# A change to a kernel

A Trainium2 kernel in raw Bass. Each change is traced through the code before it is run; then its result is given, and at the end why.

## The inputs

From the reference program:

~~~python
kernel_name = 'mk_gnn_preln_d2_gnn_r32_1e99b1'
~~~

The reference program's inputs, by name, type and shape:

~~~text
x: float32 [50000, 128]
src: int32 [25000]
dst: int32 [25000]
L0_gnn_W0: float32 [128, 128]
L0_gnn_b0: float32 [128]
L0_gnn_cw0: float32 [4]
L0_gnn_cb0: float32 [1]
L0_gnn_a0: float32 [1]
L0_gnn_g0: float32 [128]
L0_gnn_be0: float32 [128]
L0_gnn_blank0: float32 [128]
L0_gnn_W1: float32 [128, 128]
L0_gnn_b1: float32 [128]
L0_gnn_cw1: float32 [4]
L0_gnn_cb1: float32 [1]
L0_gnn_a1: float32 [1]
L0_gnn_g1: float32 [128]
L0_gnn_be1: float32 [128]
L0_gnn_blank1: float32 [128]
L1_gnn_W_msg: float32 [128, 128]
L1_gnn_b_msg: float32 [128]
L1_gnn_W_ih: float32 [384, 128]
L1_gnn_W_hh: float32 [384, 128]
L1_gnn_b_ih: float32 [384]
L1_gnn_b_hh: float32 [384]
~~~

## The kernel

This version passes the check below. Parts that the changes do not touch are left out, as marked.

~~~python
from contextlib import ExitStack
import concourse.bass as bass
from concourse import mybir
F32 = mybir.dt.float32
BF16 = mybir.dt.bfloat16
I32 = mybir.dt.int32
ALU = mybir.AluOpType
ACT = mybir.ActivationFunctionType
AX = mybir.AxisListType
P = 128
N, D, E = 50000, 128, 25000
LO, HI = 128, 392
NPAD = LO * HI
EC = 196
EPAD = P * EC
EREM = E - (P - 1) * EC
RT = 8
NCH = NPAD // (P * RT)
LASTP = (N - (NCH - 1) * P * RT) // RT
EQ = EC // NCH
JG = 14
NG = EC // JG
JC = 7
NC = EC // JC
CR = 4
CW = 512
NACT = EPAD // CW
LK0 = 120
SO0 = 126
XR = 4
HR = 4
SR = 4
AR = 3
RR = 4
OR = 3
SW = P
IDW = D + 4
LNEPS = 1e-5
BNEPS = 1e-5
STEPS = 5
FAR = 1 << 20
class Steps:
    def __init__(self, eng, sem):
        self.eng, self.sem, self.base, self.n = eng, sem, 0, 0
    def mark(self, ins):
        ins.then_inc(self.sem, 1)
        self.n += 1
    def here(self):
        return self.base + self.n
    def wait(self):
        self.eng.wait_ge(self.sem, self.here())
def table_rows(nc, st, pos, inner, tile):
    st.mark(nc.vector.tensor_scalar(inner, pos, P - 1, 2, ALU.bitwise_and, ALU.logical_shift_left))
    st.mark(nc.vector.tensor_scalar(tile, pos, 7, CW // P - 1, ALU.logical_shift_right, ALU.bitwise_and))
    st.wait()
    st.mark(nc.vector.tensor_tensor(inner, inner, tile, ALU.add))
    st.mark(nc.vector.tensor_scalar(pos, pos, 65536 - CW, None, ALU.bitwise_and))
    st.wait()
    st.mark(nc.vector.tensor_tensor(pos, pos, inner, ALU.add))
    st.wait()
def build(nc, x, src, dst, conv, gru, out):
    ctx = ExitStack()
    early = ExitStack()
    def sb(name, shape, dt=F32, c=early):
        return c.enter_context(nc.sbuf_tensor(name, shape, dt))
    def pb(name, shape, dt=F32, c=ctx):
        return c.enter_context(nc.psum_tensor(name, shape, dt))
    def sem(name):
        return ctx.enter_context(nc.semaphore(name))
    in_stage = []
    def stage_sem(name):
        in_stage.append(nc.alloc_semaphore(name=name))
        return in_stage[-1]
    def retire():
        nc.clear_and_free_semaphores(in_stage)
        nc.all_engine_barrier()
        in_stage.clear()
    def dram(name, shape, dt=F32):
        return nc.dram_tensor(name, shape, dt).ap()
    h_tab = [dram("h0_tab", (NPAD, D)), dram("h1_tab", (NPAD, D))]
    o_tab = [dram("o0_tab", (NPAD, D)), dram("o1_tab", (NPAD, D))]
    x2_tab = dram("x2_tab", (NPAD, IDW))
    ht_tab = dram("ht_tab", (D, NPAD))
    hn_tab = dram("hn_tab", (D, EPAD))
    msg_tab = [dram(f"msg{i}_tab", (NPAD, D)) for i in range(3)]
    first_tab = dram("first_tab", (NPAD, D))
    node_tab = dram("node_tab", (NPAD, 2), I32)
    sort_tab = dram("sort_tab", (EPAD, 2), I32)
    with ctx:
        ident = sb("ident", [P, P], F32, ctx)
        row0 = sb("row0", [P, P], F32, ctx)
        iota_p = sb("iota_p", [P, 1], F32, ctx)
        iota_w = sb("iota_w", [P, HI], F32, ctx)
        identb = sb("identb", [P, P], BF16)
        ones = sb("ones", [P, P])
        ones_last = sb("ones_last", [P, P])
        later = sb("later", [P, P])
        epsc = sb("epsc", [P, 1])
        edge_src = sb("edge_src", [P, EC + 3], I32)
        gat_src = sb("gat_src", [P, EC + 3], I32)
        edge_dst = sb("edge_dst", [P, EC + 4], I32)
        same1 = sb("same1", [P, EC + 2], I32)
        same2 = sb("same2", [P, EC], I32)
        put_idx = sb("put_idx", [P, EC], I32)
        src_at = sb("src_at", [P, EC], I32)
        dst_at = sb("dst_at", [P, EC], I32)
        occ = sb("occ", [P, EC])
        look = sb("look", [P, EC, 2], I32)
        pair = sb("pair", [P, EC, 2], I32)
        sort_at = sb("sort_at", [P, EC], I32)
        node_pos = sb("node_pos", [P, HI], I32)
        s_ms = sem("s1_memset")
        s_io = sem("s1_iota")
        s_src = sem("s1_sources")
        s_par = sem("s1_parameters")
        s_dst = sem("s1_destinations")
        s_dv = sem("s1_dve")
        s_dig = sem("s1_digits")
        s_xin = [sem(f"s1_x{i}") for i in range(XR + 1)]
        s_st = sem("s1_stats")
        s_mv = sem("s1_mv")
        s_root = sem("s1_root")
        s_rec = sem("s1_rec")
        s_cols = sem("s1_cols")
        s_rows = sem("s1_rows")
        s_hout = [sem("s1_h0"), sem("s1_h1")]
        s_low = sem("s1_low")
        s_hot = sem("s1_hot")
# ... lines 129 to 134 stand in the diff
        s_look = sem("s1_look")
        s_red = sem("s1_red")
        s_blw = sem("s1_blank_w")
        s_pbl = sem("s1_blank_product")
        s_bp = sem("s1_blank_row")
        s_bo = sem("s1_blank_o")
        s_fill = sem("s1_fill")
        blank_o = [sb("blank_o0", [P, D]), sb("blank_o1", [P, D])]
        blank_p = [sb("blank_p0", [P, D]), sb("blank_p1", [P, D])]
        cwb = [sb(f"cwb{i}", [P, 4]) for i in range(2)]
        cbb = [sb(f"cbb{i}", [P, 1]) for i in range(2)]
        ab = [sb(f"ab{i}", [P, 1]) for i in range(2)]
        gb = [sb(f"gb{i}", [P, D]) for i in range(2)]
        beb = [sb(f"beb{i}", [P, D]) for i in range(2)]
        filled = [sb("o_blank0", [P, RT * D]), sb("o_blank1", [P, RT * D])]
        cnt_lo = sb("cnt_lo", [P, EQ, HI])
        c1 = ExitStack()
        with c1:
            iw_i = sb("iw_i", [P, HI], I32, c1)
            ip_i = sb("ip_i", [P, 1], I32, c1)
            wt = [sb(f"wt{i}", [P, D], F32, c1) for i in range(2)]
            bb = [sb(f"bb{i}", [P, D], F32, c1) for i in range(2)]
            blc = [sb(f"blc{i}", [P, 1], F32, c1) for i in range(2)]
            blw = [sb(f"blw{i}", [P, P], F32, c1) for i in range(2)]
            dstf = sb("dstf", [P, EC + 4], F32, c1)
            tmpf = sb("tmpf", [P, EC], F32, c1)
            tmpg = sb("tmpg", [P, EC], F32, c1)
            xb = [sb(f"xb{i}", [P, RT, D], F32, c1) for i in range(XR + 1)]
            hb = [sb(f"hb{i}", [P, RT, D], F32, c1) for i in range(2)]
            stats = sb("stats", [P, RT, 6], F32, c1)
            mv = sb("mv", [P, 2, RT, 2], F32, c1)
            root = sb("root", [P, 2, RT], F32, c1)
            cols = sb("ln_cols", [P, 2, 2, RT], F32, c1)
            lof = sb("lof", [P, EC], F32, c1)
            hif = sb("hif", [P, EC], F32, c1)
            lo_i = sb("lo_i", [P, EC], I32, c1)
            hi_i = sb("hi_i", [P, EC], I32, c1)
            hot_lo = sb("hot_lo", [P, HR, EQ, P], BF16, c1)
# ... lines 173 to 181 stand in the diff
            def x_buf(i):
                return XR if i == NCH - 1 else i % XR
            @block.sync
            def _(sp):
                m = (P - 1) * EC
                last = (NCH - 1) * P * RT
                xf = x[0:last, :].rearrange("(c p t) f -> c p t f", p=P, t=RT)
                of = o_tab[0].rearrange("(c p t) f -> c p (t f)", p=P, t=RT)
                def edges(t, s, o, done):
                    for ins in (sp.dma_start(t[0:P - 1, o:o + EC], s[0:m].rearrange("(p j) -> p j", j=EC)),
                                sp.dma_start(t[P - 1:P, o:o + EREM], s[m:E].rearrange("(p j) -> p j", p=1)),
                                sp.dma_start(t[0:P - 2, o + EC:o + EC + 3],
                                             s[EC:m].rearrange("(p j) -> p j", j=EC)[:, 0:3]),
                                sp.dma_start(t[P - 2:P - 1, o + EC:o + EC + 3],
                                             s[m:m + 3].rearrange("(p j) -> p j", p=1))):
                        ins.then_inc(done, 16)
                def load(i):
                    if i >= XR:
                        sp.wait_ge(s_rows, RT * (i - XR + 1))
                    sp.dma_start(xb[x_buf(i)][:], xf[i]).then_inc(s_xin[x_buf(i)], 16)
                sp.wait_ge(s_ms, 1)
                edges(edge_src, src, 0, s_src)
                load(0)
                for i in range(2):
                    W, b, cw, cb, a, g, be, bl = conv[i]
                    sp.dma_start(wt[i][:], W).then_inc(s_par, 16)
                    sp.dma_start(blc[i][:], bl.rearrange("(p o) -> p o", o=1)).then_inc(s_par, 16)
                    for t, v in ((bb[i], b), (cwb[i], cw), (cbb[i], cb)):
                        sp.dma_start(t[:], v.partition_broadcast(P)).then_inc(s_par, 16)
                load(1)
                load(2)
                sp.wait_ge(s_ms, 2)
                edges(edge_dst, dst, 1, s_dst)
                sp.dma_start(edge_dst[1:P, 0:1], dst[0:m].rearrange("(p j) -> p j", j=EC)[:, EC - 1:EC],
                             allow_slow_non_contiguous=True).then_inc(s_dst, 16)
                for i in range(2):
                    W, b, cw, cb, a, g, be, bl = conv[i]
                    for t, v in ((ab[i], a), (gb[i], g), (beb[i], be)):
                        sp.dma_start(t[:], v.partition_broadcast(P)).then_inc(s_dst, 16)
                load(3)
                sp.wait_ge(s_ms, 3)
                sp.dma_start(xb[XR][0:LASTP], x[last:N, :].rearrange("(p t) f -> p t f", t=RT)).then_inc(s_xin[XR], 16)
                sp.wait_ge(s_bo, 1)
                for i in range(NCH):
                    if XR <= i < NCH - 1:
                        load(i)
                    sp.dma_start(of[i], filled[0][:]).then_inc(s_fill, 16)
                sp.wait_ge(s_fill, 16 * NCH)
            @block.gpsimd
            def _(pool):
                nc.gpsimd.memset(edge_src[:], NPAD).then_inc(s_ms, 1)
                nc.gpsimd.iota(iw_i[:], [[1, HI]], base=0, channel_multiplier=0).then_inc(s_io, 1)
                nc.gpsimd.iota(ip_i[:], [[1, 1]], base=0, channel_multiplier=1).then_inc(s_io, 1)
                nc.gpsimd.memset(edge_dst[:], -1).then_inc(s_ms, 1)
                nc.gpsimd.memset(xb[XR][:], 0.0).then_inc(s_ms, 1)
                pool.wait_ge(s_dig, 1)
                for i in range(NCH):
                    if i >= HR:
                        pool.wait_ge(s_red, EQ * (i - HR + 1))
                    for q in range(EQ):
                        j = EQ * i + q
                        nc.gpsimd.tensor_scalar(hot_hi[:, i % HR, q, :], iota_w[:], hif[:, j:j + 1], None,
                                                ALU.is_equal).then_inc(s_hot, 1)
            @block.vector
            def _(dve):
                st = Steps(dve, s_dv)
                def ones_of_low(i):
                    if i >= HR:
                        dve.wait_ge(s_cnt, EQ * (i - HR + 1))
                    nc.vector.tensor_tensor(hot_lo[:, i % HR], iota_w[:, 0:P].unsqueeze(1).to_broadcast([P, EQ, P]),
                                            lof[:, EQ * i:EQ * (i + 1)].unsqueeze(2).to_broadcast([P, EQ, P]),
                                            ALU.is_equal).then_inc(s_low, 1)
                def mask(i):
                    dve.wait_ge(s_same, i + 1)
                    if i >= 2:
                        dve.wait_ge(s_look, EQ * (i - 1))
                    nc.vector.tensor_tensor(same[:, i % 2], psE[:], later[:].unsqueeze(1).to_broadcast([P, EQ, P]),
                                            ALU.mult).then_inc(s_mask, 1)
                def reduce(j):
                    i, q = j // EQ, j % EQ
                    dve.wait_ge(s_look, j + 1)
                    if j >= 2:
                        dve.wait_ge(s_red, j - 1)
                    nc.vector.tensor_tensor_reduce(
                        out=junk[:, j % 2], in0=psL[q][:], in1=hot_hi[:, i % HR, q, :], scale=1.0, scalar=0.0,
                        op0=ALU.mult, op1=ALU.add, accum_out=occ[:, j:j + 1]).then_inc(s_red, 1)
                def row_stats(i, t0, t1):
                    if t0 == 0:
                        dve.wait_ge(s_xin[x_buf(i)], 16 * (i // XR + 1 if i < NCH - 1 else 1))
                        if i:
                            dve.wait_ge(s_mv, RT * i)
                    for t in range(t0, t1):
                        nc.vector.bn_stats(stats[:, t, :], xb[x_buf(i)][:, t, :]).then_inc(s_st, 1)
                def moments(i):
                    if i >= 2:
                        dve.wait_ge(s_cols, i - 1)
                    for t in range(RT):
                        dve.wait_ge(s_st, RT * i + t + 1)
                        nc.vector.bn_aggr(mv[:, i % 2, t, :], stats[:, t, :]).then_inc(s_mv, 1)
                def columns(i):
                    dve.wait_ge(s_root, i + 1)
                    if i >= 2:
                        dve.wait_ge(s_rows, RT * (i - 1))
                    nc.vector.reciprocal(cols[:, i % 2, 0, :], root[:, i % 2, :]).then_inc(s_rec, 1)
                    dve.wait_ge(s_rec, i + 1)
                    nc.vector.scalar_tensor_tensor(cols[:, i % 2, 1, :], mv[:, i % 2, :, 0], -1.0, cols[:, i % 2, 0, :],
                                                   ALU.mult, ALU.mult).then_inc(s_cols, 1)
                def blank_rows():
                    for i in range(2):
                        st.mark(nc.vector.tensor_scalar(blank_o[i][:], blank_p[i][:], cwb[i][:, 0:1], cbb[i][:, 0:1],
                                                        ALU.mult, ALU.add))
                    for m in range(1, 4):
                        st.wait()
                        for i in range(2):
                            st.mark(nc.vector.scalar_tensor_tensor(blank_o[i][:], blank_p[i][:], cwb[i][:, m:m + 1],
                                                                   blank_o[i][:], ALU.mult, ALU.add))
                    st.wait()
                    for i in range(2):
                        st.mark(nc.vector.tensor_copy(filled[i][:].rearrange("p (t f) -> p t f", f=D),
                                                      blank_o[i][:].unsqueeze(1).to_broadcast([P, RT, D])))
                    st.wait()
                    dve.sem_inc(s_bo, 1)
                def edge_indices():
                    dve.wait_ge(s_dst, 16 * 11)
                    st.mark(nc.vector.tensor_copy(dstf[:], edge_dst[:]))
                    for at, e in ((src_at, edge_src[:, 0:EC]), (dst_at, edge_dst[:, 1:EC + 1])):
                        st.wait()
                        st.mark(nc.vector.tensor_scalar(at[:], e, LO - 1, None, ALU.bitwise_and))
                        st.mark(nc.vector.tensor_scalar(sort_at[:], e, 7, None, ALU.logical_shift_right))
                        st.wait()
                        st.mark(nc.vector.tensor_copy(tmpf[:], at[:]))
                        st.mark(nc.vector.tensor_copy(tmpg[:], sort_at[:]))
                        st.wait()
                        st.mark(nc.vector.tensor_scalar(tmpf[:], tmpf[:], float(HI), None, ALU.mult))
                        st.wait()
                        st.mark(nc.vector.tensor_tensor(tmpf[:], tmpf[:], tmpg[:], ALU.add))
                        st.wait()
                        st.mark(nc.vector.tensor_scalar(at[:], tmpf[:], float(NPAD - 1), None, ALU.min))
                    st.wait()
                    st.mark(nc.vector.tensor_scalar(gat_src[:], edge_src[:], float(N), None, ALU.min))
                    st.mark(nc.vector.tensor_tensor(same1[:], dstf[:, 1:EC + 3], dstf[:, 2:EC + 4], ALU.is_equal))
                    st.mark(nc.vector.tensor_tensor(same2[:], dstf[:, 1:EC + 1], dstf[:, 3:EC + 3], ALU.is_equal))
                    st.mark(nc.vector.tensor_tensor(tmpf[:], dstf[:, 1:EC + 1], dstf[:, 0:EC], ALU.is_equal))
                    st.mark(nc.vector.tensor_scalar(tmpg[:], dstf[:, 1:EC + 1], 0.0, None, ALU.is_lt))
                    st.wait()
                    st.mark(nc.vector.tensor_tensor(tmpf[:], tmpf[:], tmpg[:], ALU.add))
                    st.wait()
                    st.mark(nc.vector.scalar_tensor_tensor(put_idx[:], tmpf[:], float(FAR), dstf[:, 1:EC + 1],
                                                           ALU.mult, ALU.add))
                    st.wait()
                dve.wait_ge(s_io, 2)
                st.mark(nc.vector.tensor_copy(iota_w[:], iw_i[:]))
# ... lines 334 to 340 stand in the diff
                st.mark(nc.vector.tensor_scalar(ident[:], iota_w[:, 0:P], iota_p[:, 0:1], None, ALU.is_equal))
                st.mark(nc.vector.tensor_scalar(row0[:], ones[:], iota_p[:, 0:1], 0.0, ALU.mult, ALU.is_equal))
                st.mark(nc.vector.tensor_scalar(ones_last[:], ones[:], iota_p[:, 0:1], float(LASTP),
                                                ALU.mult, ALU.is_lt))
                dve.wait_ge(s_src, 16 * 4)
                st.mark(nc.vector.tensor_scalar(lo_i[:], edge_src[:, 0:EC], LO - 1, None, ALU.bitwise_and))
                st.mark(nc.vector.tensor_scalar(hi_i[:], edge_src[:, 0:EC], 7, None, ALU.logical_shift_right))
                st.wait()
                st.mark(nc.vector.tensor_copy(hif[:], hi_i[:]))
                st.mark(nc.vector.tensor_copy(lof[:], lo_i[:]))
                st.wait()
                dve.sem_inc(s_dig, 1)
                for i in range(3):
                    ones_of_low(i)
                mask(0)
                for i in range(NCH):
                    for q in range(EQ):
                        if i == 0 and q == 2:
                            dve.wait_ge(s_par, 16 * 10)
                            for n in range(2):
                                nc.vector.tensor_scalar(blw[n][:], ones[:], blc[n][:, 0:1], None, ALU.mult
                                                        ).then_inc(s_blw, 1)
                        if i == 0 and q == 3:
                            dve.wait_ge(s_pbl, 2)
                            for n in range(2):
                                nc.vector.tensor_tensor(blank_p[n][:], psL[3][:, P * n:P * (n + 1)], bb[n][:], ALU.add
                                                        ).then_inc(s_bp, 1)
                            dve.wait_ge(s_bp, 2)
                            blank_rows()
                        reduce(EQ * i + q)
                        if q == 0 and i + 3 < NCH:
                            ones_of_low(i + 3)
                        if q == 1 and i:
                            columns(i - 1)
                        if q == 2 and i + 1 < NCH:
                            mask(i + 1)
                        row_stats(i, 2 * q, 2 * q + 2)
                    moments(i)
                    if i == 3:
                        edge_indices()
                columns(NCH - 1)
                dve.wait_ge(s_red, EC)
            @block.tensor
            def _(pe):
                def turned(i):
                    pe.wait_ge(s_low, i + 1)
# ... lines 387 to 402 stand in the diff
                pairs(0)
                for i in range(NCH):
                    if i + 2 < NCH:
                        turned(i + 2)
                    for q in range(EQ):
                        j = EQ * i + q
                        if q == 2 and i + 1 < NCH:
                            pairs(i + 1)
                        if i == 0 and q == 2:
                            pe.wait_ge(s_blw, 2)
                            for n in range(2):
                                nc.tensor.matmul(psL[3][:, P * n:P * (n + 1)], blw[n][:], wt[n][:], start=True, stop=True
# ... lines 415 to 430 stand in the diff
            def _(act):
                hf = h_tab[0].rearrange("(c p t) f -> c p (t f)", p=P, t=RT)
                def kept(i):
# ... lines 434 to 445 stand in the diff
                        act.wait_ge(s_rec, i - 1)
                    nc.scalar.activation(root[:, i % 2], mv[:, i % 2, :, 1], ACT.Sqrt, bias=epsc[:, 0:1]
                                         ).then_inc(s_root, 1)
                def rows(i, t0, t1):
                    if t0 == 0:
                        act.wait_ge(s_cols, i + 1)
                        if i >= 2:
                            act.wait_ge(s_hout[i % 2], 16 * (i // 2))
                    for t in range(t0, t1):
                        nc.scalar.activation(hb[i % 2][:, t, :], xb[x_buf(i)][:, t, :], ACT.Relu,
                                             bias=cols[:, i % 2, 1, t:t + 1], scale=cols[:, i % 2, 0, t:t + 1]
                                             ).then_inc(s_rows, 1)
                    if t1 == RT:
# ... lines 459 to 472 stand in the diff
                act.wait_ge(s_hout[1], 16 * (NCH // 2))
        node_look = sb("node_look", [P, HI, 2], I32)
        pay0 = sb("pay0", [P, EC, 2], I32)
        def ranks(c, psL, psH):
            s_dv3 = stage_sem("rk_dve")
            s_pe3 = stage_sem("rk_pe")
            s_out3 = stage_sem("rk_out")
            s_read = stage_sem("rk_read")
            has = sb("has", [P, HI], F32, c)
            ones_w = sb("ones_w", [P, HI], F32, c)
            upto_hi = sb("upto_hi", [P, 2, HI], F32, c)
            rank = sb("rank", [P, 2, HI], F32, c)
            late = sb("late", [P, HI], F32, c)
            row_p = sb("row_p", [P, HI], I32, c)
            row_t = sb("row_t", [P, HI], I32, c)
            ps = [t[:, 512 * h:512 * h + HI] for t in (psL, psH) for h in range(2)]
            def vector(dve):
                st = Steps(dve, s_dv3)
                st.mark(nc.vector.tensor_scalar(has[:], cnt_lo[:, 0], 0.0, None, ALU.is_gt))
                st.mark(nc.vector.memset(ones_w[:], 1.0))
                st.mark(nc.vector.memset(pay0[:, :, 0], 0))
                st.mark(nc.vector.memset(pay0[:, :, 1], -FAR))
                st.mark(nc.vector.tensor_scalar(late[:], iota_w[:], float(LO), iota_p[:, 0:1], ALU.mult, ALU.add))
                st.wait()
                dve.wait_ge(s_pe3, 4)
                for q in range(2):
                    st.mark(nc.vector.tensor_tensor_scan(upto_hi[:, q], ones_w[:], ps[2 * q], 0.0,
                                                         ALU.mult, ALU.add))
                    st.wait()
                    st.mark(nc.vector.tensor_tensor(rank[:, q], upto_hi[:, q], ps[2 * q], ALU.subtract))
                    st.wait()
                    st.mark(nc.vector.tensor_tensor(rank[:, q], rank[:, q], ps[2 * q + 1], ALU.add))
                    st.wait()
                dve.sem_inc(s_read, 1)
                st.mark(nc.vector.tensor_tensor(late[:], late[:], rank[:, 1], ALU.subtract))
                st.wait()
                st.mark(nc.vector.tensor_scalar(late[:], late[:], upto_hi[:, 1, HI - 1:HI], None, ALU.add))
                st.wait()
                st.mark(nc.vector.tensor_tensor(rank[:, 1], rank[:, 1], late[:], ALU.subtract))
                st.wait()
                st.mark(nc.vector.tensor_tensor(rank[:, 1], rank[:, 1], has[:], ALU.mult))
                st.wait()
                st.mark(nc.vector.tensor_tensor(rank[:, 1], rank[:, 1], late[:], ALU.add))
                st.wait()
                st.mark(nc.vector.tensor_scalar(late[:], rank[:, 1], float(EPAD), float(-NPAD), ALU.is_ge, ALU.mult))
                st.wait()
                st.mark(nc.vector.tensor_scalar(rank[:, 1], rank[:, 1], float(EPAD), None, ALU.add))
                st.wait()
                st.mark(nc.vector.tensor_tensor(rank[:, 1], rank[:, 1], late[:], ALU.add))
                st.wait()
                st.mark(nc.vector.tensor_copy(node_look[:, :, 0], rank[:, 0]))
                st.mark(nc.vector.tensor_copy(node_look[:, :, 1], rank[:, 1]))
                st.mark(nc.vector.tensor_copy(node_pos[:], rank[:, 1]))
                st.wait()
                table_rows(nc, st, node_pos[:], row_p[:], row_t[:])
            def tensor(pe):
                pe.wait_ge(s_dv3, 1)
                for q, m in enumerate((cnt_lo[:, 0], has[:])):
                    nc.tensor.matmul(ps[2 * q], ones[:], m, start=True, stop=True).then_inc(s_pe3, 1)
                    nc.tensor.matmul(ps[2 * q + 1], later[:], m, start=True, stop=True).then_inc(s_pe3, 1)
            def sync(sp):
                sp.wait_ge(s_dv3, 5)
                sp.dma_start(sort_tab.rearrange("(p j) w -> p j w", j=EC), pay0[:]).then_inc(s_out3, 16)
                sp.wait_ge(s_dv3, 22)
                sp.dma_start(node_tab.rearrange("(p j) w -> p j w", j=HI), node_look[:]).then_inc(s_out3, 16)
            return vector, tensor, sync, s_read, s_out3
        def columns_done(eng, s_done, count):
            for par in range(2):
                n = sum(1 for j in range(count) if j // JG % 2 == par)
                if n:
                    eng.wait_ge(s_done[par], 16 * n)
        def pool_columns(pool, s_done, table, idx, cols, j0, j1, scatter):
            for j in range(j0, j1):
# ... lines 546 to 549 left out
                if scatter:
                    ins = pool.indirect_dma_start(table, at, cols[:, j, :], None, bounds_check=EPAD - 1,
                                                  oob_is_err=False)
                else:
                    ins = pool.indirect_dma_start(cols[:, j, :], None, table, at)
                ins.then_inc(s_done[i % 2], 16)
        def convolve(layer, c, banks, bank_read):
# ... lines 557 to 575 left out
            V = [[sb(f"{n}V{i}{m}", [P, JC * D], F32, c) for m in range(4)] for i in range(2)]
            ob = [sb(f"{n}ob{i}", [P, JC, D], F32, c) for i in range(OR)]
            cwi = [sb(f"{n}cwi{m}", [P, P], F32, c) for m in range(4)]
            HW = JC * D // 2
            psS, psL, psH, psW = banks
            psO = psW[:].rearrange("p (h n) -> p h n", h=2)
            S1, L2, H2 = (t[:, 0:JC * D].rearrange("p (j f) -> p j f", f=D) for t in (psS, psL, psH))
            ms1 = psS[:, JC * D:JC * D + JC].bitcast(I32)
            ms2 = psL[:, JC * D:JC * D + JC].bitcast(I32)
# ... lines 585 to 626 left out
            def scalar(act):
                bl = blank_p[layer][:].unsqueeze(1)
                def blank_first(i):
                    if i >= 0:
                        act.wait_ge(s_used, i + 1)
                    nc.scalar.activation(S1, bl.to_broadcast([P, JC, D]), ACT.Copy).then_inc(s_f1, 1)
                    j = JC * i + 2 if i >= 0 else 0
                    nc.scalar.activation(ms1, same1[:, j:j + JC], ACT.Copy).then_inc(s_f1, 1)
                def halo(i):
# ... lines 636 to 642 left out
                    nc.scalar.activation(M[i % CR][:, 0:1, :], before, ACT.Copy).then_inc(s_halo, 1)
                    if i:
# ... lines 645 to 647 left out
                        for t in (low, high):
                            nc.scalar.activation(t[i % 2][:, 0:2, :], t[1 - i % 2][:, JC:JC + 2, :], ACT.Copy
                                                 ).then_inc(s_pairs, 1)
                def blank_second(i):
# ... lines 652 to 655 left out
                    nc.scalar.activation(L2, bl.to_broadcast([P, JC, D]), ACT.Copy).then_inc(s_f2, 1)
                    nc.scalar.activation(H2, bl.to_broadcast([P, JC, D]), ACT.Copy).then_inc(s_f2, 1)
                    nc.scalar.activation(ms2, same2[:, JC * i:JC * (i + 1)], ACT.Copy).then_inc(s_f2, 1)
# ... lines 659 to 723 left out
            def tensor(pe):
                pe.wait_ge(s_wt, 4)
                for i in range(NC):
# ... lines 727 to 729 left out
                    for h in range(2):
                        for m in range(4):
                            ins = nc.tensor.matmul(psO[:, h, 0:HW], cwi[m][:], V[i % 2][m][:, HW * h:HW * (h + 1)],
                                                   start=m == 0, stop=m == 3)
                    ins.then_inc(s_mix, 1)
            return vector, tensor, scalar, gpsimd, sync, filled_up, scattered, low + high + M, V[0] + V[1]
        def statistics(layer, c, banks, table, idx, cols, j0, j1, scatter):
# ... lines 737 to 803 left out
            def tensor(pe):
                for i in range(NCH):
                    w = ones_last if i == NCH - 1 else ones
                    for t, s, ps in ((ob[i % SR], s_u, psU), (sq[i % 2], s_q, psQ)):
                        pe.wait_ge(s, i + 1)
                        for q in range(2):
                            ins = nc.tensor.matmul(ps, w[:], t[:, 512 * q:512 * (q + 1)],
                                                   start=i == 0 and q == 0, stop=i == NCH - 1 and q == 1,
                                                   skip_group_check=True)
                    ins.then_inc(s_pe, 1)
# ... lines 814 to 816 left out
        def apply0(c, banks, spare, first_in):
# ... lines 818 to 823 left out
            s_look = [stage_sem("ap_look0"), stage_sem("ap_look1")]
# ... lines 825 to 846 left out
            def gpsimd(pool):
                pool_columns(pool, s_look, node_tab, src_at, look, LK0, EC, False)
# ... lines 849 to 851 left out
            def scalar(act):
                for i in range(NCH):
# ... lines 854 to 857 left out
                    nc.scalar.activation(ps[i % 2], ob[k][:], ACT.Copy).then_inc(s_o, 1)
# ... lines 859 to 865 left out
            def vector(dve):
# ... lines 867 to 869 left out
                def slots():
                    st4 = Steps(dve, s_dv4)
                    def do(ins):
                        st4.mark(ins)
                        st4.wait()
                    first_in(dve)
                    columns_done(dve, s_look, EC - LK0)
# ... lines 877 to 900 left out
        def apply1(c, banks, spare, small, first_in):
# ... lines 902 to 932 left out
            psT, psM = (t[:].rearrange("p (t f) -> p t f", f=D) for t in banks[0:2])
            halves = (slice(0, RT // 2), slice(RT // 2, RT))
            fv = first_tab.rearrange("(p j) f -> p j f", j=HI)
# ... lines 936 to 957 left out
            def scalar(act):
# ... lines 959 to 964 left out
                def state_rows(i):
# ... lines 966 to 969 left out
                    for t in range(RT):
                        nc.scalar.activation(hrow[i % 2][:, t, :], r[:, t, 0:D], ACT.Identity, bias=r[:, t, D + 2:D + 3],
                                             scale=r[:, t, D + 1:D + 2]).then_inc(s_hrow, 1)
                def states(i):
                    if i >= 2:
                        act.wait_ge(s_pm, 2 * (i - 1))
                    for h in range(2):
                        act.wait_ge(s_tr, RT * i + RT // 2 * (h + 1))
                        nc.scalar.activation(hT[i % 2][:, halves[h], :], psT[:, halves[h], :], ACT.Relu).then_inc(s_hT, 1)
                def messages(i):
                    if i >= MR:
                        act.wait_ge(s_mst[i % MR], 32 * (i // MR))
                    for h in range(2):
                        act.wait_ge(s_pm, 2 * i + h + 1)
                        nc.scalar.activation(mrow[2 * (i % MR) + h], psM[:, halves[h], :], ACT.Copy).then_inc(s_mo, 1)
# ... lines 985 to 988 left out
                for i in range(NCH + 4):
                    if i < NCH:
# ... lines 991 to 994 left out
                        nc.scalar.activation(ps[i % 2], ob[k][:], ACT.Copy).then_inc(s_o, 1)
# ... lines 996 to 1005 left out
            def tensor(pe):
                def transposes(i):
                    if i:
                        pe.wait_ge(s_hT, 2 * i)
                    for t in range(RT):
                        pe.wait_ge(s_hrow, RT * i + t + 1)
                        nc.tensor.transpose(psT[:, t, :], hrow[i % 2][:, t, :], ident[:]).then_inc(s_tr, 1)
                def messages(i):
                    for h in range(2):
# ... lines 1015 to 1017 left out
                        nc.tensor.matmul(psM[:, halves[h], :], row0[:], b1[:], start=True, stop=False,
                                         skip_group_check=True)
                        for t in range(RT // 2 * h, RT // 2 * (h + 1)):
                            ins = nc.tensor.matmul(psM[:, t, :], hT[i % 2][:, t, :], w1[:], start=False, stop=True,
                                                   skip_group_check=True)
                        ins.then_inc(s_pm, 1)
# ... lines 1024 to 1091 left out
        def psum_pairs(c, name):
            return [pb(f"{name}{i}", [P, 2 * 512], F32, c) for i in range(4)]
# ... lines 1094 to 1181 left out
        TPC = CW // P
# ... lines 1183 to 1206 left out
        with c5:
# ... lines 1208 to 1218 left out
            psT = [pb(f"i_psT{i}", [P, TPC, P], F32, c5) for i in range(2)]
            psHN = [pb(f"i_psHN{i}", [P, CW], F32, c5) for i in range(2)]
            psR = [pb(f"i_psR{i}", [P, CW], F32, c5) for i in range(2)]
            psZ = pb("i_psZ", [P, CW], F32, c5)
            psM1 = pb("i_psNext", [P, TPC, D], F32, c5)
# ... lines 1224 to 1226 left out
            def _(sp):
# ... lines 1228 to 1232 left out
                for ins in loads:
                    ins.then_inc(s_w, 16)
# ... lines 1235 to 1271 left out
            def _(dve):
                st = Steps(dve, s_dv)
                def do(ins):
                    st.mark(ins)
# ... lines 1276 to 1333 left out
            def _(act):
                def rows(i):
# ... lines 1336 to 1338 left out
                    for t in range(TPC):
                        r = xb[i % XR][:, 1, t, :]
                        nc.scalar.activation(rb[i % 2][:, 1, t, :], r[:, 0:D], ACT.Identity, bias=r[:, D + 2:D + 3],
                                             scale=r[:, D + 1:D + 2]).then_inc(s_relu, 1)
                def states(j):
# ... lines 1344 to 1347 left out
                    for h in range(2):
                        act.wait_ge(s_tr, 2 * TPC * j + TPC * (h + 1))
                        nc.scalar.activation(hT[j % 2][:, h], psT[h][:].rearrange("f t p -> f (t p)"), ACT.Relu
# ... lines 1351 to 1372 left out
            def _(pe):
# ... lines 1374 to 1377 left out
                def transposes(i):
                    for h in range(2):
# ... lines 1380 to 1382 left out
                        for t in range(TPC):
                            nc.tensor.transpose(psT[h][:, t, :], rb[i % 2][:, h, t, :], ident[:]).then_inc(s_tr, 1)
# ... lines 1385 to 1395 left out
                def next_messages(j):
# ... lines 1397 to 1401 left out
                    for t in range(TPC):
                        ins = nc.tensor.matmul(psM1[:, t, :], hnew[j % 2][:, P * t:P * (t + 1)], wmsg[:],
                                               start=True, stop=True)
                    ins.then_inc(s_pm1, 1)
# ... lines 1406 to 1415 left out
        hst_n, mst_n, x2_n, count = [], [], [], [[0, 0, 0], [0, 0, 0]]
        for k, (s, h, i) in enumerate(JOBS):
            n = count[k % 2]
# ... lines 1419 to 1475 left out
        with c6:
# ... lines 1477 to 1494 left out
            psHN = [pb(f"r_psHN{i}", [P, CW], F32, c6) for i in range(2)]
            psR = pb("r_psR", [P, CW], F32, c6)
            psZ = pb("r_psZ", [P, CW], F32, c6)
            psI = pb("r_psI", [P, CW], F32, c6)
            psM = pb("r_psM", [P, TPC, D], F32, c6)
            psS = [pb(f"r_psS{i}", [P, TQ, SW], F32, c6) for i in range(2)]
# ... lines 1501 to 1515 left out
            def _(sp):
# ... lines 1517 to 1605 left out
                for par in range(2):
                    sp.wait_ge(s_ost[par], 16 * ((len(TABLE) + 1 - par) // 2))
                    sp.wait_ge(s_hst[par], 16 * count[par][0])
                    sp.wait_ge(s_mst[par], 16 * count[par][1])
# ... lines 1610 to 1645 left out
            def _(pe):
                def finish(k):
# ... lines 1648 to 1650 left out
                    for t in range(TPC):
                        if last(k):
                            ins = nc.tensor.transpose(psM[:, t, :], hnew[k % 2][:, P * t:P * (t + 1)], ident[:])
                        else:
                            ins = nc.tensor.matmul(psM[:, t, :], hnew[k % 2][:, P * t:P * (t + 1)], wmsg[:],
                                                   start=True, stop=True)
                    ins.then_inc(s_pm, 1)
# ... lines 1658 to 1693 left out
                def state_part(k, g, ps):
                    edges = JOBS[k][1]
                    ins = nc.tensor.matmul(ps, whh[:, g * D:(g + 1) * D], hin[k % 3][:], start=True, stop=not edges)
                    if not edges:
                        ins.then_inc((s_pr, s_pz)[g], 1)
# ... lines 1699 to 1774 left out
            def _(act):
# ... lines 1776 to 1789 left out
                def select(g):
# ... lines 1791 to 1799 left out
                    nc.scalar.activation(sel[g % 2][:], dist[:], ACT.Relu, bias=1.0, scale=-1.0).then_inc(s_sb, 1)
                for s in range(STEPS):
# ... lines 1802 to 1819 left out
                    for i in range(HALF):
# ... lines 1821 to 1836 left out
                        if s < FIN1:
# ... lines 1838 to 1840 left out
                            nc.scalar.activation(agg[:, CW * i:CW * (i + 1)], zero[:], ACT.Copy).then_inc(s_clr, 1)
# ... lines 1842 to 1963 left out
def normalise(nc, st, h, o, a, scale, shift):
    st.mark(nc.vector.scalar_tensor_tensor(o[:], h[:], a[:, 0:1], o[:], ALU.mult, ALU.add))
    st.wait()
    st.mark(nc.vector.tensor_tensor(o[:], o[:], scale, ALU.mult))
# ... lines 1968 to 1991 left out
~~~

## The check

Each version is built for the chip and then run in the instruction-level simulator with its race detector on. The run must end, and the outputs must be finite and agree with the reference within bounds. A version can fail by a data race, a semaphore race, a deadlock, NaN or inf, wrong values, a read of memory that it has not written, or a refusal by the build. The simulator fills memory that was never written with NaN and refuses most reads of bytes that still belong to an earlier tile.

## Change 1, to the kernel above

~~~diff
--- before.py
+++ after.py
@@ -129,6 +129,7 @@
         s_hotT = sem("s1_hotT")
         s_hotc = sem("s1_hotc")
         s_same = sem("s1_same")
+        s_cross = sem("s1_cross")
         s_mask = sem("s1_mask")
         s_cnt = sem("s1_cnt")
         s_run = sem("s1_run")
@@ -173,9 +174,11 @@
             hot_hi = sb("hot_hi", [P, HR, EQ, HI], BF16, c1)
             hotT = sb("hotT", [P, 2, EQ, P], F32, c1)
             same = sb("same", [P, 2, EQ, P], BF16, c1)
+            cross = sb("cross", [P, 2, EQ // 2, P], BF16, c1)
             junk = sb("junk", [P, 2, HI], F32, c1)
-            psT = [pb(f"psT{i}", [P, EQ, P], BF16, c1) for i in range(2)]
+            psT = pb("psT", [P, 2, EQ, P], BF16, c1)
             psE = pb("psE", [P, EQ, P], F32, c1)
+            psX = pb("psX", [P, EQ // 2, P], F32, c1)
             psC = pb("psC", [P, HI], F32, c1)
             psL = [pb(f"psL{i}", [P, HI], F32, c1) for i in range(EQ)]
             block = c1.enter_context(nc.Block())
@@ -334,7 +337,7 @@
                 st.mark(nc.vector.tensor_copy(iota_p[:], ip_i[:]))
                 st.mark(nc.vector.memset(ones[:], 1.0))
                 st.mark(nc.vector.memset(epsc[:], LNEPS))
-                st.mark(nc.vector.memset(cnt_lo[:, 0], 0.0))
+                st.mark(nc.vector.memset(cnt_lo[:, 2], 0.0))
                 st.wait()
                 st.mark(nc.vector.tensor_scalar(identb[:], iota_w[:, 0:P], iota_p[:, 0:1], None, ALU.is_equal))
                 st.mark(nc.vector.tensor_scalar(later[:], iota_w[:, 0:P], iota_p[:, 0:1], None, ALU.is_gt))
@@ -387,16 +390,27 @@
                     if i >= 2:
                         pe.wait_ge(s_hotc, i - 1)
                     for q in range(EQ):
-                        ins = nc.tensor.transpose(psT[i % 2][:, q, :], hot_lo[:, i % HR, q, :], identb[:])
+                        ins = nc.tensor.transpose(psT[:, i % 2, q, :], hot_lo[:, i % HR, q, :], identb[:])
                     ins.then_inc(s_hotT, 1)
                 def pairs(i):
                     pe.wait_ge(s_hotc, i + 1)
                     if i:
                         pe.wait_ge(s_mask, i)
+                        pe.wait_ge(s_cross, i)
                     for q in range(EQ):
-                        ins = nc.tensor.matmul(psE[:, q, :], hotT[:, i % 2, q, :], hotT[:, i % 2, q, :],
+                        nc.tensor.matmul(psE[:, q, :], hotT[:, i % 2, q, :], hotT[:, i % 2, q, :], start=True, stop=True)
+                    for q in range(0, EQ, 2):
+                        ins = nc.tensor.matmul(psX[:, q // 2, :], hotT[:, i % 2, q, :], hotT[:, i % 2, q + 1, :],
                                                start=True, stop=True)
                     ins.then_inc(s_same, 1)
+                def counts(i, q):
+                    r = (EQ * i + q) // 2
+                    if r:
+                        pe.wait_ge(s_run, r)
+                    for j in (2 * r, 2 * r + 1):
+                        pe.wait_ge(s_hot, j + 1)
+                        nc.tensor.matmul(psC[:], hot_lo[:, i % HR, j % EQ, :], hot_hi[:, i % HR, j % EQ, :], start=j == 0,
+                                         stop=True, skip_group_check=True).then_inc(s_cnt, 1)
                 pe.wait_ge(s_dv, 10)
                 turned(0)
                 turned(1)
@@ -415,16 +429,19 @@
                                                  ).then_inc(s_pbl, 1)
                         if i == 0 and q == 3:
                             pe.wait_ge(s_bp, 2)
-                        pe.wait_ge(s_hot, j + 1)
-                        if j:
-                            pe.wait_ge(s_run, j)
-                        nc.tensor.matmul(psC[:], hot_lo[:, i % HR, q, :], hot_hi[:, i % HR, q, :], start=j == 0, stop=True,
-                                         skip_group_check=True).then_inc(s_cnt, 1)
+                        if q % 2 == 0:
+                            counts(i, q)
                         if j >= EQ:
                             pe.wait_ge(s_red, j - EQ + 1)
-                        nc.tensor.matmul(psL[q][:], hotT[:, i % 2, q, :], cnt_lo[:, j % EQ, :], start=True, stop=False)
+                        nc.tensor.matmul(psL[q][:], hotT[:, i % 2, q, :], cnt_lo[:, (j // 2 + 2) % EQ, :],
+                                         start=True, stop=False)
                         if q == 0:
                             pe.wait_ge(s_mask, i + 1)
+                        if q == 1:
+                            pe.wait_ge(s_cross, i + 1)
+                        if q % 2:
+                            nc.tensor.matmul(psL[q][:], cross[:, i % 2, q // 2, :], hot_hi[:, i % HR, q - 1, :],
+                                             start=False, stop=False)
                         nc.tensor.matmul(psL[q][:], same[:, i % 2, q, :], hot_hi[:, i % HR, q, :], start=False, stop=True
                                          ).then_inc(s_look, 1)
             @block.scalar
@@ -434,12 +451,17 @@
                     act.wait_ge(s_hotT, i + 1)
                     if i >= 2:
                         act.wait_ge(s_look, EQ * (i - 1))
-                    nc.scalar.activation(hotT[:, i % 2], psT[i % 2][:], ACT.Copy).then_inc(s_hotc, 1)
-                def count(j):
-                    act.wait_ge(s_cnt, j + 1)
-                    if j >= EQ:
-                        act.wait_ge(s_look, j - EQ + 2)
-                    nc.scalar.activation(cnt_lo[:, (j + 1) % EQ, :], psC[:], ACT.Copy).then_inc(s_run, 1)
+                    nc.scalar.activation(hotT[:, i % 2], psT[:, i % 2], ACT.Copy).then_inc(s_hotc, 1)
+                def count(r):
+                    act.wait_ge(s_cnt, 2 * (r + 1))
+                    if r >= EQ - 1:
+                        act.wait_ge(s_look, 2 * (r - EQ + 2))
+                    nc.scalar.activation(cnt_lo[:, (r + 3) % EQ, :], psC[:], ACT.Copy).then_inc(s_run, 1)
+                def crossed(i):
+                    act.wait_ge(s_same, i + 1)
+                    if i >= 2:
+                        act.wait_ge(s_look, EQ * (i - 1))
+                    nc.scalar.activation(cross[:, i % 2], psX[:], ACT.Copy).then_inc(s_cross, 1)
                 def roots(i):
                     act.wait_ge(s_mv, RT * (i + 1))
                     if i >= 2:
@@ -459,14 +481,17 @@
                         act.wait_ge(s_rows, RT * (i + 1))
                         act.dma_start(hf[i], hb[i % 2][:].rearrange("p t f -> p (t f)")).then_inc(s_hout[i % 2], 16)
                 kept(0)
+                crossed(0)
                 for i in range(NCH + 2):
                     if i + 1 < NCH:
                         kept(i + 1)
                     if 1 <= i <= NCH:
                         roots(i - 1)
                     for q in range(EQ):
-                        if i < NCH:
-                            count(EQ * i + q)
+                        if i < NCH and q % 2:
+                            count((EQ * i + q) // 2)
+                        if q == 3 and i + 1 < NCH:
+                            crossed(i + 1)
                         if i >= 2:
                             rows(i - 2, 2 * q, 2 * q + 2)
                 act.wait_ge(s_hout[0], 16 * (NCH // 2 + 1))
~~~

### Trace

1. Hunks in order.
 - New semaphore `s_cross`.
 - New SBUF `cross` [P,2,2,P] BF16. `psT` goes from two tensors to one [P,2,EQ,P] BF16. New PSUM `psX` [P,2,P] F32.
 - The zeroed `cnt_lo` slot goes from 0 to 2.
 - PE: `turned` writes `psT[:, i % 2, q, :]`; `pairs` waits on `s_cross` and also fills `psX`; new `counts(i, q)`.
 - PE main loop: counts run per pair of columns, the lookup reads slot `(j // 2 + 2) % EQ`, and odd q adds a `cross` matmul.
 - ACT: `kept` reads `psT[:, i % 2]`, `count` goes by pair r, and there is a new `crossed`.
 - ACT loop: `crossed(0)` before it, `count` at odd q, `crossed(i + 1)` at q = 3.

2. Constants: NPAD = 50176, NCH = 49, EC = 196, EQ = 4, so 98 pairs. PSUM bytes per partition: old `psT` 2 × 1024, `psE` 2048, `psC` 1568, four `psL` of 1568. With one bank each that is 8 banks. New: `psT` 2 × 4 × 128 × 2 = 2048 (one whole bank), `psE` 2048, `psX` 1024, `psC`, four `psL`: again 8. It fits. `cross` adds 1024 B of SBUF, which is small.

3. Is the arithmetic still right? Column j = 2r looks up slot (r+2)%4. `count(r)` writes (r+3)%4, so that slot comes from `count(r-1)`, the total before pair r. For r = 0 it is slot 2, now memset to zero. An odd column also needs its even partner: `psX[a,b]` is the dot product of hotT(q)[:,a] and hotT(q+1)[:,b], 1 where the low digits agree. Used as the stationary operand, it gives `sum_a X[a,b] * hot_hi[q-1][a,:]`, the missing term. The values are 0 and 1, exact in BF16. The last write is `count(97)`, slot 100 % 4 = 0, the `cnt_lo[:, 0]` read by `ranks`. Values agree.

4. Can `count(r)` overwrite a slot still being looked up? Slot (r+3)%4 was last read by pair r-3, columns 2r-6 and 2r-5, which end at s_look = 2r-4. The wait is `2 * (r - EQ + 2)` = 2r-4. At r = 3 it is 2, which protects zero slot 2. At r = 97 it is 190. Closed. The read after write is covered by `pe.wait_ge(s_run, r)` in `counts`, ahead of both lookups of the pair.

5. `psC`: pair r issues two matmuls after `s_run >= r`, so `count(r-1)` has finished reading. ACT waits for `2 * (r + 1)`, both increments. Only j = 0 starts the group. PE writes land in issue order, as the Trainium skill's page on PSUM states. Closed.

6. Buffers of the new term. `crossed(i)` overwrites `cross[:, i % 2]` after `s_look >= 4(i-1)`, the end of chunk i-2. PE at q = 1 waits for `s_cross >= i+1` before its first read, and q = 3 follows. `psX` is rewritten only after `s_cross >= i`. `hot_hi[..., q-1, :]` is held until reduce for that chunk, later than the odd lookup. `hot_lo` is released by `s_cnt` of chunk i-4, and its transposes precede those counts on PE. All close. The operands are SBUF for PE and PSUM to SBUF for ACT, both legal.

7. Is there a cycle? Start: ACT `kept(0)` needs turned(0); `crossed(0)` needs pairs(0), which needs only `kept(0)`. Then `kept(1)` and `count(0)` at q = 1 need counts(0,0). PE at i = 0, q = 2 wants hotc 2, mask 1, cross 1, all produced earlier. Middle, i = 20: `crossed(21)` at ACT q = 3 needs s_same 22 from pairs(21) at PE i = 20, q = 2. That needs `kept(21)`, at the head of the same ACT trip, and `crossed(20)` from the trip before. `count(41)` needs s_cnt 84 from counts(20,2), which needs s_run 41 from `count(40)` at q = 1. Last, i = 48: `crossed` is skipped and `count(97)` waits for s_cnt 196. No cycle.

8. The merged `psT`. Writer: `nc.tensor.transpose(psT[:, i % 2, q, :], ...)`. Reader: `nc.scalar.activation(hotT[:, i % 2], psT[:, i % 2], ACT.Copy)`. The halves are distinct bytes but, filling 2048 B, lie in one bank and cover all four quadrants. The Trainium skill's page on PSUM says that two engines on the same bank and quadrant at once collide even at disjoint columns, with an error and wrong data. Is PE kept away from the bank while ACT reads?

9. First trip: PE issues `turned(0)` then `turned(1)`. The second waits only on `s_low >= 2`, since its `s_hotc` wait is under `if i >= 2`. ACT `kept(0)` starts on `s_hotT >= 1`. Nothing orders `kept(0)`, reading half 0, against `turned(1)`, writing half 1.
 Next: after pairs(0), `turned(2)` waits for `s_low >= 3` and `s_hotc >= 1`. ACT, after `crossed(0)`, runs `kept(1)` on `s_hotT >= 2`. `turned(2)` writes half 0 while `kept(1)` may read half 1.

10. Middle trip, i = 20: PE runs `turned(22)`, whose own wait is `s_hotc >= 21`, meaning `kept(20)`; pairs(20) earlier asked for the same 21. ACT runs `kept(21)` at its trip 20, once s_hotT is 22 and s_look is 80. PE reached s_look = 80 at the end of trip 19, immediately before `turned(22)`. So both become ready at nearly the same point, with no edge. The pattern recurs in every trip through `turned(48)` at i = 46.

11. Did the old layout have this? There `psT[0]` and `psT[1]` were separate tensors. If each has its own bank, the one-chunk-behind wait was enough. How raw PSUM tensors are placed is not printed, but eight whole-bank tensors match the old set exactly. In the new form the sharing needs no such assumption about two tensors: one 2048-byte tensor holds both halves.

12. Weighing. Counts, cross term, slots and semaphores close. The one fault found is the missing order between PE transposes and the ACT copy inside the shared `psT` bank, open from the first two chunks. It needs the check to judge PSUM by bank; by bytes alone the halves are disjoint and the version would pass. The forecast is a PSUM bank conflict between `turned(i+1)` and `kept(i)`, met at the start.

Verdict before the run: it fails with a data race (chance of passing: 36 in 100).

### Result

The version failed with a data race.

~~~text
PsumBankConflict: PSUM bank conflict (core 0): Activation READ(psT) and the earlier PE WRITE(psT) both use PSUM bank 0, partitions 0-31, and nothing orders them: the earlier instruction is PE instruction #8 and engine Activation is only synchronized with PE instructions through #4.
Prior Instruction I-2956 :  PE Matmult out=[dt.bfloat16@psT_set+896:[[1024, 128], [1, 128]]] in=[dt.bfloat16@identb_set:[[128, 128], [1, 128]], dt.bfloat16@hot_lo_set+896:[[2048, 128], [1, 128]]] start_tensor_calc=True stop_tensor_calc=True is_transpose=True tile_size=(128, 128) tile_position=(0, 0)  update:S[s1_hotT]++1
Current Instruction I-4954 : ACT Activation wait:S[s1_hotT]>=1 out=[dt.float32@hotT_set:[[1024, 128], [1, 512]]] in=[dt.bfloat16@psT_set:[[1024, 128], [1, 512]], 0, 1, 0] func=ActivationFunctionType.Copy  update:S[s1_hotc]++1
~~~

## Trying a fix

Steps 8 to 10 found it: in the first trip `kept(0)` reads `psT` after `s1_hotT` >= 1, synchronized only through PE #4, while PE #8, writing at psT+896, belongs to `turned(1)`. Each `turned(i)` must wait for `kept(i - 1)`, because eight full banks leave no ninth.

~~~diff
--- before.py
+++ after.py
@@ -388,6 +388,6 @@
                 def turned(i):
                     pe.wait_ge(s_low, i + 1)
-                    if i >= 2:
-                        pe.wait_ge(s_hotc, i - 1)
+                    if i:
+                        pe.wait_ge(s_hotc, i)
                     for q in range(EQ):
                         ins = nc.tensor.transpose(psT[:, i % 2, q, :], hot_lo[:, i % HR, q, :], identb[:])
~~~

Transposes and copies now alternate: `kept(i)` waits for `s_hotT` at i + 1, and `turned(i + 1)` waits for `s_hotc` at i + 1. The new risk is a cycle, but `turned(1)` needs only `kept(0)`, and `turned(i + 2)` needs `kept(i + 1)`, whose lookups, `pairs(i)` and `turned(i + 1)` PE has already issued. The patch takes no space. A second fault hidden by the first, perhaps around `psX` or `cross`, is the remaining doubt; their waits close on recount. Chance of passing: 90 in 100.

The patched version passed the check.

The run confirms that no fault remains that this check sees; the patched version was not run on a chip. The wait cures the fault and keeps the whole change. It gives up the overlap of `turned(i + 1)` with `kept(i)`. "must wait" and "eight full banks" overstate: `psX` fills 1024 of 2048 bytes, and rotating `psL` over three tensors, with its waits recounted, would free a bank for a second `psT`.

## Why change 1 failed

The deciding rule is the Trainium skill's page on PSUM: two engines on one bank and quadrant collide even at disjoint columns. Before the change, `psT` was two tensors, which the passing check bears out as lying in different banks, so the missing wait did no harm.

On a chip (not run), overlapping accesses would raise the collision error and mostly give wrong read data, by that page.

The trace in hindsight. Steps 8 and 9 decided it and hold.

Step 7 is false at "`kept(1)` and `count(0)` at q = 1 need counts(0,0)": `kept(1)` waits only on `s_hotT` >= 2, from `turned(1)`; only `count(0)` needs `counts(0, 0)`. Its finding of no cycle stands.

The result settles step 12's doubt: between two engines the check judges PSUM by bank and quadrant, not by bytes alone. The patched version keeps the pair counts and `cross` term, which supports steps 3 to 6 and the finding of step 7. Step 11 rightly left raw placement open. The failing run stopped at the first pair and did not report the later overlap of step 10; the same wait closes it.

To carry over. When two PSUM buffers used by two engines are merged into one tensor, work out whether both halves share a 2 KiB bank in the same 32-partition quadrant, and if so check that waits order every access of one half by one engine against the other engine's accesses of the other half.
